# Two-tower recurrent MLP: 128 steps feeding a sigmoid back per row

A Trainium2 kernel in raw Bass, and a series of changes to it. Each change is traced through the code, then its result is given.

The kernel runs 128 recurrent steps over a batch of 512, split into two column groups of 256 for the flat tower. The tensor engine does the matmuls into PSUM, the scalar engine adds some biases and applies the sigmoid, and the vector engine does the residual sums and each leaky step as the maximum of 0.2x and x. The path tower does not depend on the fed-back `delta`, so a prologue and the `ahead1` and `ahead2` arguments run it one or two steps early through shared buffers such as `p_t1` and `p_t2`. Inputs and first-layer weights are split into a high and a low float32r part, and the sync queue loads each step's slice into `x_split` and stores `delta` three steps behind the loads. All order across engines comes from counting semaphores, most of them raised once per step.

## The reference

~~~python
import numpy as np
import jax
import jax.numpy as jnp
def _softmax(x, axis=-1):
    return jax.nn.softmax(x, axis=axis)
def _gelu(x):
    return jax.nn.gelu(x, approximate=True)
def _silu(x):
    return jax.nn.silu(x)
def _sigmoid(x):
    return jax.nn.sigmoid(x)
def _layernorm(x, axis=-1, eps=1e-05):
    m = jnp.mean(x, axis=axis, keepdims=True)
    v = jnp.var(x, axis=axis, keepdims=True)
    return (x - m) / jnp.sqrt(v + eps)
def _scatter_add(tgt, idx, src, axis=0):
    return tgt.at[idx].add(src)
def _segment_sum(src, seg, n):
    return jax.ops.segment_sum(src, seg, n)
kernel_name = 'mk_rec_standalone_d1_rec_r8_79db5d'
def setup_inputs(seed: int=0):
    np.random.seed(seed)
    _w = jnp.asarray
    def _rec_inputs():
        import jax
        import jax.numpy as jnp
        _rk = jax.random.key(seed)
        r_feats = -0.000596345 + 1.00056 * jax.random.normal(jax.random.fold_in(_rk, 1), (512, 128, 12), jnp.float32)
        return r_feats
    r_feats = _rec_inputs()
    def _L0_rec_setup():
        import jax, jax.numpy as jnp
        import numpy as np
        B, N, HID = (256, 128, 128)
        N_FLAT, N_PATH = (4, 8)
        DELTA_IDX = 3
        NEG = 0.2
        def _leaky(x):
            return jnp.where(x >= 0, x, NEG * x)
        def _tower(x, w_in, b_in, blocks):
            h = _leaky(x @ w_in + b_in)
            for w1, b1, w2, b2 in blocks:
                h = _leaky(_leaky(h @ w1 + b1) @ w2 + b2 + h)
            return h
        key = jax.random.key(seed)
        ks = iter(jax.random.split(key, 32))
        def W(i, o):
            return jax.random.normal(next(ks), (i, o), jnp.float32) / np.float32(np.sqrt(i))
        def bvec(o):
            return jax.random.normal(next(ks), (o,), jnp.float32) * 0.01
        inp = {'feats': jax.random.normal(next(ks), (B, N, N_FLAT + N_PATH), jnp.float32)}
        inp.update(fw_in=W(N_FLAT, HID), fb_in=bvec(HID), fr1_w1=W(HID, HID), fr1_b1=bvec(HID), fr1_w2=W(HID, HID), fr1_b2=bvec(HID), fr2_w1=W(HID, HID), fr2_b1=bvec(HID), fr2_w2=W(HID, HID), fr2_b2=bvec(HID))
        inp.update(pw_in=W(N_PATH, HID), pb_in=bvec(HID), pr1_w1=W(HID, HID), pr1_b1=bvec(HID), pr1_w2=W(HID, HID), pr1_b2=bvec(HID), pr2_w1=W(HID, HID), pr2_b1=bvec(HID), pr2_w2=W(HID, HID), pr2_b2=bvec(HID))
        inp.update(cw1=W(2 * HID, HID), cb1=bvec(HID), cw2=W(HID, 1), cb2=bvec(1))
        return inp
    _L0_rec_all = _L0_rec_setup()
    _L0_rec_in = {k: v for k, v in _L0_rec_all.items() if k in ('fw_in', 'fb_in', 'fr1_w1', 'fr1_b1', 'fr1_w2', 'fr1_b2', 'fr2_w1', 'fr2_b1', 'fr2_w2', 'fr2_b2', 'pw_in', 'pb_in', 'pr1_w1', 'pr1_b1', 'pr1_w2', 'pr1_b2', 'pr2_w1', 'pr2_b1', 'pr2_w2', 'pr2_b2', 'cw1', 'cb1', 'cw2', 'cb2')}
    del _L0_rec_all
    return {'r_feats': r_feats, 'L0_rec_fw_in': _L0_rec_in['fw_in'], 'L0_rec_fb_in': _L0_rec_in['fb_in'], 'L0_rec_fr1_w1': _L0_rec_in['fr1_w1'], 'L0_rec_fr1_b1': _L0_rec_in['fr1_b1'], 'L0_rec_fr1_w2': _L0_rec_in['fr1_w2'], 'L0_rec_fr1_b2': _L0_rec_in['fr1_b2'], 'L0_rec_fr2_w1': _L0_rec_in['fr2_w1'], 'L0_rec_fr2_b1': _L0_rec_in['fr2_b1'], 'L0_rec_fr2_w2': _L0_rec_in['fr2_w2'], 'L0_rec_fr2_b2': _L0_rec_in['fr2_b2'], 'L0_rec_pw_in': _L0_rec_in['pw_in'], 'L0_rec_pb_in': _L0_rec_in['pb_in'], 'L0_rec_pr1_w1': _L0_rec_in['pr1_w1'], 'L0_rec_pr1_b1': _L0_rec_in['pr1_b1'], 'L0_rec_pr1_w2': _L0_rec_in['pr1_w2'], 'L0_rec_pr1_b2': _L0_rec_in['pr1_b2'], 'L0_rec_pr2_w1': _L0_rec_in['pr2_w1'], 'L0_rec_pr2_b1': _L0_rec_in['pr2_b1'], 'L0_rec_pr2_w2': _L0_rec_in['pr2_w2'], 'L0_rec_pr2_b2': _L0_rec_in['pr2_b2'], 'L0_rec_cw1': _L0_rec_in['cw1'], 'L0_rec_cb1': _L0_rec_in['cb1'], 'L0_rec_cw2': _L0_rec_in['cw2'], 'L0_rec_cb2': _L0_rec_in['cb2']}
def reference(r_feats, L0_rec_fw_in, L0_rec_fb_in, L0_rec_fr1_w1, L0_rec_fr1_b1, L0_rec_fr1_w2, L0_rec_fr1_b2, L0_rec_fr2_w1, L0_rec_fr2_b1, L0_rec_fr2_w2, L0_rec_fr2_b2, L0_rec_pw_in, L0_rec_pb_in, L0_rec_pr1_w1, L0_rec_pr1_b1, L0_rec_pr1_w2, L0_rec_pr1_b2, L0_rec_pr2_w1, L0_rec_pr2_b1, L0_rec_pr2_w2, L0_rec_pr2_b2, L0_rec_cw1, L0_rec_cb1, L0_rec_cw2, L0_rec_cb2):
    import jax
    import jax.numpy as jnp
    def _L0_rec_ref(feats, fw_in, fb_in, fr1_w1, fr1_b1, fr1_w2, fr1_b2, fr2_w1, fr2_b1, fr2_w2, fr2_b2, pw_in, pb_in, pr1_w1, pr1_b1, pr1_w2, pr1_b2, pr2_w1, pr2_b1, pr2_w2, pr2_b2, cw1, cb1, cw2, cb2):
        import jax, jax.numpy as jnp
        import numpy as np
        B, N, HID = (256, 128, 128)
        N_FLAT, N_PATH = (4, 8)
        DELTA_IDX = 3
        NEG = 0.2
        def _leaky(x):
            return jnp.where(x >= 0, x, NEG * x)
        def _tower(x, w_in, b_in, blocks):
            h = _leaky(x @ w_in + b_in)
            for w1, b1, w2, b2 in blocks:
                h = _leaky(_leaky(h @ w1 + b1) @ w2 + b2 + h)
            return h
        batch, n, _ = feats.shape
        flat_blocks = [(fr1_w1, fr1_b1, fr1_w2, fr1_b2), (fr2_w1, fr2_b1, fr2_w2, fr2_b2)]
        path_blocks = [(pr1_w1, pr1_b1, pr1_w2, pr1_b2), (pr2_w1, pr2_b1, pr2_w2, pr2_b2)]
        def step(prev_delta, xk):
            fk, k = xk
            d = jnp.where(k == 0, fk[:, DELTA_IDX], jax.lax.stop_gradient(prev_delta))
            fk = fk.at[:, DELTA_IDX].set(d)
            fe = _tower(fk[:, :N_FLAT], fw_in, fb_in, flat_blocks)
            pe = _tower(fk[:, N_FLAT:], pw_in, pb_in, path_blocks)
            h = _leaky(jnp.concatenate([fe, pe], axis=-1) @ cw1 + cb1)
            delta = jax.nn.sigmoid(h @ cw2 + cb2)[:, 0]
            return (delta, delta)
        xs = (jnp.swapaxes(feats, 0, 1), jnp.arange(n))
        _, deltas = jax.lax.scan(step, jnp.zeros((batch,), feats.dtype), xs)
        return jnp.swapaxes(deltas, 0, 1)
    y = _L0_rec_ref(r_feats, L0_rec_fw_in, L0_rec_fb_in, L0_rec_fr1_w1, L0_rec_fr1_b1, L0_rec_fr1_w2, L0_rec_fr1_b2, L0_rec_fr2_w1, L0_rec_fr2_b1, L0_rec_fr2_w2, L0_rec_fr2_b2, L0_rec_pw_in, L0_rec_pb_in, L0_rec_pr1_w1, L0_rec_pr1_b1, L0_rec_pr1_w2, L0_rec_pr1_b2, L0_rec_pr2_w1, L0_rec_pr2_b1, L0_rec_pr2_w2, L0_rec_pr2_b2, L0_rec_cw1, L0_rec_cb1, L0_rec_cw2, L0_rec_cb2)
    return y
_drawn_inputs = setup_inputs
def setup_inputs(seed=0):
    import zlib
    import numpy as np
    out = dict(_drawn_inputs(seed))
    spreads = {}
    factors = {'L0_rec_fb_in': 23.907,
     'L0_rec_fr1_b1': 46.548,
     'L0_rec_fr1_b2': 32.406,
     'L0_rec_fr2_b1': 8.0,
     'L0_rec_fr2_b2': 8.0,
     'L0_rec_pb_in': 25.603,
     'L0_rec_pr1_b1': 32.746,
     'L0_rec_pr1_b2': 30.726,
     'L0_rec_pr2_b1': 35.856,
     'L0_rec_pr2_b2': 31.703,
     'L0_rec_cb1': 30.625}
    for name, (base, spread) in spreads.items():
        noise = np.random.default_rng([zlib.crc32(name.encode()), seed]).standard_normal(out[name].shape)
        drawn = base * np.exp(spread * noise) if base else spread * noise
        out[name] = jnp.asarray(drawn.astype(out[name].dtype))
    for name, factor in factors.items():
        out[name] = (out[name] * factor).astype(out[name].dtype)
    return out
~~~

## The kernel

This version passes the check below.

~~~python
import numpy as np
import concourse.bass as bass
from concourse import mybir
from contextlib import ExitStack
STEPS, BATCH, FEATS, HID = 128, 512, 12, 128
N_FLAT, DELTA = 4, 3
NEG = 0.2
GROUPS = 2
G = BATCH // GROUPS
QUAD = 32
CHUNKS = 4
CHUNK_STEPS = STEPS // CHUNKS
CHUNK_COLS = CHUNK_STEPS * FEATS * BATCH // 128
AHEAD = 3
HIDDEN = ["fr1_w1", "fr1_w2", "fr2_w1", "fr2_w2", "pr1_w1", "pr1_w2", "pr2_w1", "pr2_w2"]
BIASES = ["fr1_b1", "fr1_b2", "fr2_b1", "fr2_b2", "pr1_b1", "pr1_b2", "pr2_b1", "pr2_b2", "cb1", "cb2"]
def build(nc, x, x_hi, x_lo, w, out):
    fp32, fp32r = mybir.dt.float32, mybir.dt.float32r
    ALU, ACT = mybir.AluOpType, mybir.ActivationFunctionType
    ctx = ExitStack()
    with ctx:
        def sb(name, shape, dt=fp32):
            return ctx.enter_context(nc.sbuf_tensor(name, shape, dt))
        def bank(name):
            return ctx.enter_context(nc.psum_tensor(name, [128, 512], fp32))
        def sem(name):
            return ctx.enter_context(nc.semaphore(name))
        def per_group(name):
            return [sem(f"{name}_{g}") for g in range(GROUPS)]
        hidden = {n: sb(n, [HID, HID]) for n in HIDDEN}
        comb_flat, comb_path = sb("comb_flat", [HID, HID]), sb("comb_path", [HID, HID])
        bias = {n: sb(n + "_col", [HID, 1]) for n in BIASES}
        cw2_col, cw2_rep = sb("cw2_col", [HID, 1]), sb("cw2_rep", [HID, HID])
        delta_w = sb("delta_w", [HID, 1])
        in_raw = {t: sb(f"in_raw_{t}", [128, HID]) for t in "fp"}
        in_split = {t: sb(f"in_split_{t}", [128, HID], fp32r) for t in "fp"}
        chunk_x = [sb(f"chunk_x{c}", [128, CHUNK_COLS]) for c in range(CHUNKS)]
        chunk_hi = [sb(f"chunk_hi{c}", [128, CHUNK_COLS], fp32r) for c in range(CHUNKS)]
        chunk_lo = [sb(f"chunk_lo{c}", [128, CHUNK_COLS], fp32r) for c in range(CHUNKS)]
        x_split = [sb(f"x_split{p}", [128, BATCH], fp32r) for p in range(2)]
        p_in, p_mid1, p_mid2 = sb("p_in", [HID, BATCH]), sb("p_mid1", [HID, BATCH]), sb("p_mid2", [HID, BATCH])
        p_t1, p_t2 = sb("p_t1", [HID, BATCH]), sb("p_t2", [HID, BATCH])
        p_sum1, p_sum2 = sb("p_sum1", [HID, BATCH]), sb("p_sum2", [HID, BATCH])
        p_res1 = [sb(f"p_res1_{p}", [HID, BATCH]) for p in range(2)]
        p_res2 = [sb(f"p_res2_{p}", [HID, BATCH]) for p in range(2)]
        f_t, f_in, f_mid1, f_mid2, f_res1, f_res2, head = (
            [sb(f"{n}_{g}", [HID, G]) for g in range(GROUPS)]
            for n in ("f_t", "f_in", "f_mid1", "f_mid2", "f_res1", "f_res2", "head"))
        delta = [sb(f"delta{p}", [HID, BATCH]) for p in range(2)]
        ps_flat = [bank(f"ps_flat{g}") for g in range(GROUPS)]
        ps_head = [bank(f"ps_head{g}") for g in range(GROUPS)]
        ps_path1, ps_path2 = bank("ps_path1"), bank("ps_path2")
        def layer(b, g):
            return b[g][:, 0:G]
        def second(b, g):
            return b[g][:, G:2 * G]
        def cols(t, g):
            return t[:, g * G:(g + 1) * G]
        s_pads, s_in_zero, s_in_loaded, s_w_loaded, s_b_loaded = (
            sem("s_pads"), sem("s_in_zero"), sem("s_in_loaded"), sem("s_w_loaded"), sem("s_b_loaded"))
        s_in_hi, s_in_split, s_cw2, s_delta0 = sem("s_in_hi"), sem("s_in_split"), sem("s_cw2"), sem("s_delta0")
        s_chunk_loaded, s_chunk_hi, s_chunk_split, s_chunk_stored = (
            [sem(f"{n}{c}") for c in range(CHUNKS)]
            for n in ("s_chunk_loaded", "s_chunk_hi", "s_chunk_split", "s_chunk_stored"))
        s_x_loaded = [sem(f"s_x_loaded{p}") for p in range(2)]
        s_stored = sem("s_stored")
        s_p_in_mm, s_p_in_t, s_p_in_h, s_p1a_mm, s_p1a_t, s_p1a_h, s_p1b_mm, s_p1b_t, s_p1b_h = (sem(n) for n in (
            "s_p_in_mm", "s_p_in_t", "s_p_in_h", "s_p1a_mm", "s_p1a_t", "s_p1a_h", "s_p1b_mm", "s_p1b_t", "s_p1b_h"))
        s_p2a_mm, s_p2a_t, s_p2a_h, s_p2b_mm, s_p2b_t, s_p2b_h = (sem(n) for n in (
            "s_p2a_mm", "s_p2a_t", "s_p2a_h", "s_p2b_mm", "s_p2b_t", "s_p2b_h"))
        s_f_in_mm, s_f_in_t, s_f_in_h, s_f1a_mm, s_f1a_t, s_f1a_h, s_f1b_mm, s_f1b_t, s_f1b_h = (
            per_group(n) for n in ("s_f_in_mm", "s_f_in_t", "s_f_in_h", "s_f1a_mm", "s_f1a_t", "s_f1a_h",
                                   "s_f1b_mm", "s_f1b_t", "s_f1b_h"))
        s_f2a_mm, s_f2a_t, s_f2a_h, s_f2b_mm, s_f2b_t, s_f2b_h = (
            per_group(n) for n in ("s_f2a_mm", "s_f2a_t", "s_f2a_h", "s_f2b_mm", "s_f2b_t", "s_f2b_h"))
        s_head_mm, s_head_t, s_head_h, s_out_mm, s_delta = (
            per_group(n) for n in ("s_head_mm", "s_head_t", "s_head_h", "s_out_mm", "s_delta"))
        N_W, N_B, N_IN = 16 * (len(HIDDEN) + 2), 16 * (len(BIASES) + 2), 16 * 16
        x_rows = x.rearrange("s f b -> (s f b)").rearrange("(r n) -> r n", n=CHUNK_COLS)
        hi_rows = x_hi.rearrange("s f b -> (s f b)").rearrange("(r n) -> r n", n=CHUNK_COLS)
        lo_rows = x_lo.rearrange("s f b -> (s f b)").rearrange("(r n) -> r n", n=CHUNK_COLS)
        block = ctx.enter_context(nc.Block())
        def over_steps(eng, step):
            step(0, 0, True, True)
            step(1, 1, True, True)
            with eng.Fori(2, STEPS - 3, 2) as k:
                step(k, 0, True, True)
                step(k + 1, 1, True, True)
            step(STEPS - 2, 0, False, True)
            step(STEPS - 1, 1, False, False)
        @block.sync
        def _(sp):
            def load_x(k, par):
                if not (isinstance(k, int) and k < 2):
                    sp.wait_ge(s_p_in_mm, k - 1)
                    for g in range(GROUPS):
                        sp.wait_ge(s_f_in_mm[g], k - 1)
                for q, part in enumerate((x_hi, x_hi, x_lo, x_lo)):
                    sp.dma_start(x_split[par][q * QUAD:q * QUAD + FEATS, :].bitcast(fp32),
                                 part[bass.ds(k, 1), :, :].rearrange("a f b -> (a f) b")).then_inc(s_x_loaded[par], 16)
            def store_delta(k, par):
                for g in range(GROUPS):
                    sp.wait_ge(s_delta[g], k + 1)
                sp.dma_start(out[bass.ds(k, 1), :], delta[par][0:1, :]).then_inc(s_stored, 16)
            def store_chunk(c):
                sp.wait_ge(s_chunk_split[c], 1)
                sp.dma_start(hi_rows[c * 128:(c + 1) * 128, :], chunk_hi[c][:, :].bitcast(fp32)).then_inc(s_chunk_stored[c], 16)
                sp.dma_start(lo_rows[c * 128:(c + 1) * 128, :], chunk_lo[c][:, :].bitcast(fp32)).then_inc(s_chunk_stored[c], 16)
            def load_chunk(c):
                sp.dma_start(chunk_x[c][:, :], x_rows[c * 128:(c + 1) * 128, :]).then_inc(s_chunk_loaded[c], 16)
            load_chunk(0)
            for n in HIDDEN:
                sp.dma_start(hidden[n][:, :], w[n]).then_inc(s_w_loaded, 16)
            sp.dma_start(comb_flat[:, :], w["cw1"][0:HID, :]).then_inc(s_w_loaded, 16)
            sp.dma_start(comb_path[:, :], w["cw1"][HID:2 * HID, :]).then_inc(s_w_loaded, 16)
            sp.dma_start(delta[1][:, :], x[0, DELTA:DELTA + 1, :].to_broadcast([HID, BATCH])).then_inc(s_delta0, 16)
            for c in range(1, CHUNKS):
                load_chunk(c)
            store_chunk(0)
            sp.wait_ge(s_pads, 2)
            for c in range(CHUNKS):
                sp.wait_ge(s_chunk_stored[c], 32)
                first = c * CHUNK_STEPS
                if c == 0:
                    for k in range(AHEAD):
                        load_x(k, k % 2)
                    store_first = AHEAD
                    for k in range(AHEAD, AHEAD + 1):
                        load_x(k, k % 2)
                        store_delta(k - AHEAD, (k - AHEAD) % 2)
                    first = AHEAD + 1
                    for later in range(1, CHUNKS):
                        store_chunk(later)
                with sp.Fori(first, (c + 1) * CHUNK_STEPS - 1, 2) as k:
                    for n in range(2):
                        load_x(k + n, n)
                        store_delta(k + n - AHEAD, 1 - n)
            for k in range(STEPS - AHEAD, STEPS):
                store_delta(k, k % 2)
            sp.wait_ge(s_stored, 16 * STEPS)
        @block.gpsimd
        def _(pool):
            for t in "fp":
                last = pool.memset(in_raw[t][:, :], 0.0)
            last.then_inc(s_in_zero, 1)
            for p in range(2):
                last = pool.memset(x_split[p][:, :].bitcast(fp32), 0.0)
            last.then_inc(s_pads, 1)
            pool.wait_ge(s_pads, 1)
            for p in range(2):
                last = pool.memset(x_split[p][0:2 * QUAD, :].bitcast(fp32), 1.0)
            last.then_inc(s_pads, 1)
            pool.wait_ge(s_pads, 2)
            for c in range(1, CHUNKS):
                pool.wait_ge(s_chunk_loaded[c], 16)
                pool.tensor_copy(chunk_hi[c][:, :], chunk_x[c][:, :]).then_inc(s_chunk_hi[c], 1)
                pool.wait_ge(s_chunk_hi[c], 1)
                pool.tensor_tensor(chunk_lo[c][:, :], chunk_x[c][:, :], chunk_hi[c][:, :].bitcast(fp32),
                                   ALU.subtract).then_inc(s_chunk_split[c], 1)
        @block.scalar
        def _(act):
            act.wait_ge(s_in_zero, 1)
            for q in range(4):
                r = q * QUAD
                act.dma_start(in_raw["f"][r:r + DELTA, :], w["fw_in"][0:DELTA, :]).then_inc(s_in_loaded, 16)
                act.dma_start(in_raw["p"][r + N_FLAT:r + FEATS, :], w["pw_in"]).then_inc(s_in_loaded, 16)
                act.dma_start(in_raw["f"][r + FEATS:r + FEATS + 1, :], w["fb_in"].rearrange("(a n) -> a n", a=1))\
                   .then_inc(s_in_loaded, 16)
                act.dma_start(in_raw["p"][r + FEATS:r + FEATS + 1, :], w["pb_in"].rearrange("(a n) -> a n", a=1))\
                   .then_inc(s_in_loaded, 16)
            for n in BIASES[:-1]:
                act.dma_start(bias[n][:, :], w[n].rearrange("(p a) -> p a", a=1)).then_inc(s_b_loaded, 16)
            act.dma_start(bias["cb2"][:, :], w["cb2"].rearrange("(p a) -> p a", a=1).to_broadcast([HID, 1]))\
               .then_inc(s_b_loaded, 16)
            act.dma_start(cw2_col[:, :], w["cw2"]).then_inc(s_b_loaded, 16)
            act.dma_start(delta_w[:, :], w["fw_in"][DELTA, :].rearrange("(p a) -> p a", a=1))\
               .then_inc(s_b_loaded, 16)
            act.preload_act_table(ACT.Sigmoid)
            act.wait_ge(s_b_loaded, N_B)
            def path_in(k):
                act.wait_ge(s_p_in_mm, k + 1)
                act.activation(p_t1[:, :], ps_path1[:, :], ACT.Identity).then_inc(s_p_in_t, 1)
            def path_1a(k):
                act.wait_ge(s_p1a_mm, k + 1)
                act.activation(p_t1[:, :], ps_path1[:, :], ACT.Identity,
                               bias=bias["pr1_b1"][:, :]).then_inc(s_p1a_t, 1)
            def path_2a(k):
                act.wait_ge(s_p2a_mm, k + 1)
                act.activation(p_t2[:, :], ps_path2[:, :], ACT.Identity,
                               bias=bias["pr2_b1"][:, :]).then_inc(s_p2a_t, 1)
            path_in(0)
            path_1a(0)
            path_in(1)
            path_2a(0)
            path_1a(1)
            def step(k, par, ahead1, ahead2):
                for g in range(GROUPS):
                    act.wait_ge(s_f1a_mm[g], k + 1)
                    act.activation(f_t[g][:, :], layer(ps_flat, g), ACT.Identity,
                                   bias=bias["fr1_b1"][:, :]).then_inc(s_f1a_t[g], 1)
                if ahead1:
                    path_in(k + 2)
                if ahead2:
                    path_2a(k + 1)
                for g in range(GROUPS):
                    act.wait_ge(s_f2a_mm[g], k + 1)
                    act.activation(f_t[g][:, :], layer(ps_flat, g), ACT.Identity,
                                   bias=bias["fr2_b1"][:, :]).then_inc(s_f2a_t[g], 1)
                if ahead1:
                    path_1a(k + 2)
                for g in range(GROUPS):
                    act.wait_ge(s_head_mm[g], k + 1)
                    act.activation(f_t[g][:, :], layer(ps_head, g), ACT.Identity,
                                   bias=bias["cb1"][:, :]).then_inc(s_head_t[g], 1)
                if not (isinstance(k, int) and k < 1):
                    act.wait_ge(s_stored, 16 * k)
                for g in range(GROUPS):
                    act.wait_ge(s_out_mm[g], k + 1)
                    act.activation(cols(delta[par], g), second(ps_head, g), ACT.Sigmoid,
                                   bias=bias["cb2"][:, :]).then_inc(s_delta[g], 1)
            over_steps(act, step)
        @block.vector
        def _(dve):
            dve.wait_ge(s_chunk_loaded[0], 16)
            dve.tensor_copy(chunk_hi[0][:, :], chunk_x[0][:, :]).then_inc(s_chunk_hi[0], 1)
            dve.wait_ge(s_chunk_hi[0], 1)
            dve.tensor_tensor(chunk_lo[0][:, :], chunk_x[0][:, :], chunk_hi[0][:, :].bitcast(fp32),
                              ALU.subtract).then_inc(s_chunk_split[0], 1)
            dve.wait_ge(s_in_loaded, N_IN)
            for t in "fp":
                dve.tensor_copy(in_split[t][:, :], in_raw[t][:, :]).then_inc(s_in_hi, 1)
            dve.wait_ge(s_in_hi, 2)
            for t in "fp":
                for q in (1, 3):
                    rows = slice(q * QUAD, (q + 1) * QUAD)
                    dve.tensor_tensor(in_split[t][rows, :], in_raw[t][rows, :],
                                      in_split[t][rows, :].bitcast(fp32), ALU.subtract).then_inc(s_in_split, 1)
            dve.wait_ge(s_b_loaded, N_B)
            dve.tensor_copy(cw2_rep[:, :], cw2_col[:, :].to_broadcast([HID, HID])).then_inc(s_cw2, 1)
            def leaky(dst, src):
                return dve.scalar_tensor_tensor(dst, src, NEG, src, ALU.mult, ALU.max)
            def path_in(k):
                dve.wait_ge(s_p_in_t, k + 1)
                leaky(p_in[:, :], p_t1[:, :]).then_inc(s_p_in_h, 1)
            def path_1a(k):
                dve.wait_ge(s_p1a_t, k + 1)
                leaky(p_mid1[:, :], p_t1[:, :]).then_inc(s_p1a_h, 1)
            def path_1b(k, par):
                dve.wait_ge(s_p1b_mm, k + 1)
                dve.scalar_tensor_tensor(p_sum1[:, :], ps_path1[:, :], bias["pr1_b2"][:, :], p_in[:, :],
                                         ALU.add, ALU.add).then_inc(s_p1b_t, 1)
                dve.wait_ge(s_p1b_t, k + 1)
                leaky(p_res1[par][:, :], p_sum1[:, :]).then_inc(s_p1b_h, 1)
            def path_2a(k):
                dve.wait_ge(s_p2a_t, k + 1)
                leaky(p_mid2[:, :], p_t2[:, :]).then_inc(s_p2a_h, 1)
            def path_2b(k, par):
                dve.wait_ge(s_p2b_mm, k + 1)
                dve.scalar_tensor_tensor(p_sum2[:, :], ps_path2[:, :], bias["pr2_b2"][:, :], p_res1[par][:, :],
                                         ALU.add, ALU.add).then_inc(s_p2b_t, 1)
                dve.wait_ge(s_p2b_t, k + 1)
                leaky(p_res2[par][:, :], p_sum2[:, :]).then_inc(s_p2b_h, 1)
            path_in(0)
            path_1a(0)
            path_1b(0, 0)
            path_in(1)
            path_2a(0)
            path_1a(1)
            path_2b(0, 0)
            path_1b(1, 1)
            dve.wait_ge(s_delta0, 16)
            def flat_in(k, par, g):
                dve.wait_ge(s_f_in_mm[g], k + 1)
                if not (isinstance(k, int) and k < 1):
                    dve.wait_ge(s_delta[g], k)
                dve.scalar_tensor_tensor(f_t[g][:, :], cols(delta[1 - par], g), delta_w[:, :],
                                         second(ps_flat, g), ALU.mult, ALU.add).then_inc(s_f_in_t[g], 1)
                dve.wait_ge(s_f_in_t[g], k + 1)
                leaky(f_in[g][:, :], f_t[g][:, :]).then_inc(s_f_in_h[g], 1)
            def flat_mid(k, g, t_done, dst, done):
                dve.wait_ge(t_done[g], k + 1)
                leaky(dst[g][:, :], f_t[g][:, :]).then_inc(done[g], 1)
            def flat_res(k, g, mm_done, b, old, t_done, dst, done):
                dve.wait_ge(mm_done[g], k + 1)
                dve.scalar_tensor_tensor(f_t[g][:, :], layer(ps_flat, g), bias[b][:, :], old[g][:, :],
                                         ALU.add, ALU.add).then_inc(t_done[g], 1)
                dve.wait_ge(t_done[g], k + 1)
                leaky(dst[g][:, :], f_t[g][:, :]).then_inc(done[g], 1)
            def step(k, par, ahead1, ahead2):
                for g in range(GROUPS):
                    flat_in(k, par, g)
                for g in range(GROUPS):
                    flat_mid(k, g, s_f1a_t, f_mid1, s_f1a_h)
                if ahead1:
                    path_in(k + 2)
                for g in range(GROUPS):
                    flat_res(k, g, s_f1b_mm, "fr1_b2", f_in, s_f1b_t, f_res1, s_f1b_h)
                if ahead2:
                    path_2a(k + 1)
                for g in range(GROUPS):
                    flat_mid(k, g, s_f2a_t, f_mid2, s_f2a_h)
                if ahead1:
                    path_1a(k + 2)
                for g in range(GROUPS):
                    flat_res(k, g, s_f2b_mm, "fr2_b2", f_res1, s_f2b_t, f_res2, s_f2b_h)
                if ahead2:
                    path_2b(k + 1, 1 - par)
                for g in range(GROUPS):
                    flat_mid(k, g, s_head_t, head, s_head_h)
                if ahead1:
                    path_1b(k + 2, par)
            over_steps(dve, step)
        @block.tensor
        def _(pe):
            def half(name, bank_, src, g):
                return pe.matmul(cols(bank_, g), hidden[name][:, :], cols(src, g), start=True, stop=True)
            def path_in(k, par):
                pe.wait_ge(s_x_loaded[par], 32 * k + (64 if par == 0 else 32))
                if not (isinstance(k, int) and k < 1):
                    pe.wait_ge(s_p1b_t, k)
                pe.matmul(ps_path1[:, :], in_split["p"][:, :], x_split[par][:, :],
                          start=True, stop=True).then_inc(s_p_in_mm, 1)
            def path_1a(k):
                pe.wait_ge(s_p_in_h, k + 1)
                half("pr1_w1", ps_path1, p_in, 0)
                half("pr1_w1", ps_path1, p_in, 1).then_inc(s_p1a_mm, 1)
            def path_1b(k):
                pe.wait_ge(s_p1a_h, k + 1)
                half("pr1_w2", ps_path1, p_mid1, 0)
                half("pr1_w2", ps_path1, p_mid1, 1).then_inc(s_p1b_mm, 1)
            def path_2a_first(k, par):
                pe.wait_ge(s_p1b_h, k + 1)
                if not (isinstance(k, int) and k < 1):
                    pe.wait_ge(s_p2b_t, k)
                half("pr2_w1", ps_path2, p_res1[par], 0)
            def path_2a_second(par):
                half("pr2_w1", ps_path2, p_res1[par], 1).then_inc(s_p2a_mm, 1)
            def path_2b(k):
                pe.wait_ge(s_p2a_h, k + 1)
                half("pr2_w2", ps_path2, p_mid2, 0)
                half("pr2_w2", ps_path2, p_mid2, 1).then_inc(s_p2b_mm, 1)
            def features(g, par):
                pe.matmul(second(ps_flat, g), in_split["f"][:, :], cols(x_split[par], g),
                          start=True, stop=True).then_inc(s_f_in_mm[g], 1)
            def combine_path(k, par, g):
                pe.wait_ge(s_p2b_h, k + 1)
                pe.matmul(layer(ps_head, g), comb_path[:, :], cols(p_res2[par], g), start=True, stop=False)
            def flat(k, g, ready, name, src, done):
                pe.wait_ge(ready[g], k + 1)
                pe.matmul(layer(ps_flat, g), hidden[name][:, :], src[g][:, :],
                          start=True, stop=True).then_inc(done[g], 1)
            pe.wait_ge(s_in_split, 4)
            path_in(0, 0)
            pe.wait_ge(s_w_loaded, N_W)
            path_1a(0)
            path_1b(0)
            path_in(1, 1)
            path_2a_first(0, 0)
            path_2a_second(0)
            path_1a(1)
            path_2b(0)
            for g in range(GROUPS):
                features(g, 0)
            path_1b(1)
            pe.wait_ge(s_cw2, 1)
            def step(k, par, ahead1, ahead2):
                for g in range(GROUPS):
                    flat(k, g, s_f_in_h, "fr1_w1", f_in, s_f1a_mm)
                if ahead1:
                    path_in(k + 2, par)
                if ahead2:
                    path_2a_first(k + 1, 1 - par)
                for g in range(GROUPS):
                    flat(k, g, s_f1a_h, "fr1_w2", f_mid1, s_f1b_mm)
                if ahead2:
                    path_2a_second(1 - par)
                combine_path(k, par, 0)
                for g in range(GROUPS):
                    flat(k, g, s_f1b_h, "fr2_w1", f_res1, s_f2a_mm)
                combine_path(k, par, 1)
                if ahead1:
                    path_1a(k + 2)
                for g in range(GROUPS):
                    flat(k, g, s_f2a_h, "fr2_w2", f_mid2, s_f2b_mm)
                if ahead2:
                    path_2b(k + 1)
                for g in range(GROUPS):
                    pe.wait_ge(s_f2b_h[g], k + 1)
                    pe.matmul(layer(ps_head, g), comb_flat[:, :], f_res2[g][:, :],
                              start=False, stop=True).then_inc(s_head_mm[g], 1)
                if ahead2:
                    for g in range(GROUPS):
                        features(g, 1 - par)
                for g in range(GROUPS):
                    pe.wait_ge(s_head_h[g], k + 1)
                    pe.matmul(second(ps_head, g), cw2_rep[:, :], head[g][:, :],
                              start=True, stop=True).then_inc(s_out_mm[g], 1)
                if ahead1:
                    path_1b(k + 2)
            over_steps(pe, step)
def kernel(**inputs):
    import concourse.bacc as bacc
    from concourse.bass_utils import run_bass_kernel_spmd
    nc = bacc.Bacc("TRN2", target_bir_lowering=False, num_devices=1)
    x_host = np.ascontiguousarray(np.transpose(inputs["r_feats"], (1, 2, 0)))
    arrays = {"x": x_host}
    x = nc.dram_tensor("x", x_host.shape, mybir.dt.float32, kind="ExternalInput").ap()
    w = {}
    for name in inputs:
        if name != "r_feats":
            short = name.replace("L0_rec_", "")
            arrays["in_" + short] = np.ascontiguousarray(inputs[name])
            w[short] = nc.dram_tensor("in_" + short, arrays["in_" + short].shape, mybir.dt.float32,
                                      kind="ExternalInput").ap()
    out = nc.dram_tensor("out", (STEPS, BATCH), mybir.dt.float32, kind="ExternalOutput").ap()
    x_hi = nc.dram_tensor("x_hi", x_host.shape, mybir.dt.float32, kind="Internal").ap()
    x_lo = nc.dram_tensor("x_lo", x_host.shape, mybir.dt.float32, kind="Internal").ap()
    build(nc, x, x_hi, x_lo, w, out)
    result = run_bass_kernel_spmd(nc, [arrays], core_ids=[0])
    return np.ascontiguousarray(np.transpose(result.results[0]["out"], (1, 0)))
~~~

## The check

Each version is built for the chip and then run in the instruction-level simulator with its race detector on. The run must end, and the outputs must be finite and agree with the reference within bounds. A version can fail by a data race (a PSUM bank conflict among them), a semaphore race, a deadlock, NaN or inf, wrong values, a read of memory that it has not written, or a refusal by the build. The simulator fills memory that was never written with NaN and refuses most reads of bytes that still belong to an earlier tile.

## Change 1, to the kernel above

~~~diff
--- before.py
+++ after.py
@@ -40,7 +40,6 @@
         x_split = [sb(f"x_split{p}", [128, BATCH], fp32r) for p in range(2)]
         p_in, p_mid1, p_mid2 = sb("p_in", [HID, BATCH]), sb("p_mid1", [HID, BATCH]), sb("p_mid2", [HID, BATCH])
         p_t1, p_t2 = sb("p_t1", [HID, BATCH]), sb("p_t2", [HID, BATCH])
-        p_sum1, p_sum2 = sb("p_sum1", [HID, BATCH]), sb("p_sum2", [HID, BATCH])
         p_res1 = [sb(f"p_res1_{p}", [HID, BATCH]) for p in range(2)]
         p_res2 = [sb(f"p_res2_{p}", [HID, BATCH]) for p in range(2)]
         f_t, f_in, f_mid1, f_mid2, f_res1, f_res2, head = (
@@ -81,9 +80,7 @@
         lo_rows = x_lo.rearrange("s f b -> (s f b)").rearrange("(r n) -> r n", n=CHUNK_COLS)
         block = ctx.enter_context(nc.Block())
         def over_steps(eng, step):
-            step(0, 0, True, True)
-            step(1, 1, True, True)
-            with eng.Fori(2, STEPS - 3, 2) as k:
+            with eng.Fori(0, STEPS - 3, 2) as k:
                 step(k, 0, True, True)
                 step(k + 1, 1, True, True)
             step(STEPS - 2, 0, False, True)
@@ -212,8 +209,7 @@
                     act.wait_ge(s_head_mm[g], k + 1)
                     act.activation(f_t[g][:, :], layer(ps_head, g), ACT.Identity,
                                    bias=bias["cb1"][:, :]).then_inc(s_head_t[g], 1)
-                if not (isinstance(k, int) and k < 1):
-                    act.wait_ge(s_stored, 16 * k)
+                act.wait_ge(s_stored, 16 * k)
                 for g in range(GROUPS):
                     act.wait_ge(s_out_mm[g], k + 1)
                     act.activation(cols(delta[par], g), second(ps_head, g), ACT.Sigmoid,
@@ -247,19 +243,19 @@
                 leaky(p_mid1[:, :], p_t1[:, :]).then_inc(s_p1a_h, 1)
             def path_1b(k, par):
                 dve.wait_ge(s_p1b_mm, k + 1)
-                dve.scalar_tensor_tensor(p_sum1[:, :], ps_path1[:, :], bias["pr1_b2"][:, :], p_in[:, :],
+                dve.scalar_tensor_tensor(p_t1[:, :], ps_path1[:, :], bias["pr1_b2"][:, :], p_in[:, :],
                                          ALU.add, ALU.add).then_inc(s_p1b_t, 1)
                 dve.wait_ge(s_p1b_t, k + 1)
-                leaky(p_res1[par][:, :], p_sum1[:, :]).then_inc(s_p1b_h, 1)
+                leaky(p_res1[par][:, :], p_t1[:, :]).then_inc(s_p1b_h, 1)
             def path_2a(k):
                 dve.wait_ge(s_p2a_t, k + 1)
                 leaky(p_mid2[:, :], p_t2[:, :]).then_inc(s_p2a_h, 1)
             def path_2b(k, par):
                 dve.wait_ge(s_p2b_mm, k + 1)
-                dve.scalar_tensor_tensor(p_sum2[:, :], ps_path2[:, :], bias["pr2_b2"][:, :], p_res1[par][:, :],
+                dve.scalar_tensor_tensor(p_t2[:, :], ps_path2[:, :], bias["pr2_b2"][:, :], p_res1[par][:, :],
                                          ALU.add, ALU.add).then_inc(s_p2b_t, 1)
                 dve.wait_ge(s_p2b_t, k + 1)
-                leaky(p_res2[par][:, :], p_sum2[:, :]).then_inc(s_p2b_h, 1)
+                leaky(p_res2[par][:, :], p_t2[:, :]).then_inc(s_p2b_h, 1)
             path_in(0)
             path_1a(0)
             path_1b(0, 0)
@@ -271,8 +267,7 @@
             dve.wait_ge(s_delta0, 16)
             def flat_in(k, par, g):
                 dve.wait_ge(s_f_in_mm[g], k + 1)
-                if not (isinstance(k, int) and k < 1):
-                    dve.wait_ge(s_delta[g], k)
+                dve.wait_ge(s_delta[g], k)
                 dve.scalar_tensor_tensor(f_t[g][:, :], cols(delta[1 - par], g), delta_w[:, :],
                                          second(ps_flat, g), ALU.mult, ALU.add).then_inc(s_f_in_t[g], 1)
                 dve.wait_ge(s_f_in_t[g], k + 1)
~~~

The change removes `p_sum1` and `p_sum2`, so `path_1b` and `path_2b` keep their sums in `p_t1` and `p_t2`, starts the `over_steps` loop at 0, and drops two first-step guards. Two things are to be checked: whether `path_1b`'s `leaky` has finished reading `p_t1` before the next `path_in` activation writes it, and whether `path_2b`'s `leaky` has finished reading `p_t2` before the next `path_2a` activation writes it.

In the prologue the scalar queue holds `path_in(0)`, `path_1a(0)`, `path_in(1)`. `path_in(1)` writes `p_t1` behind one wait, `s_p_in_mm` at 2. The second increment comes from the tensor engine's `path_in(1, 1)`, which waits for `s_x_loaded[1]` at 64 and for `s_p1b_t` at 1. On the vector engine `path_1b(0, 0)` writes its sum into `p_t1` and raises `s_p1b_t` to 1. Its `leaky` starts on that same count, reads `p_t1` and raises only `s_p1b_h`.

One count therefore releases both the `leaky` and the matmul that leads to the activation. Nothing on that path waits for `s_p1b_h`, so the activation may overwrite `p_t1` while `leaky` reads it.

For `p_t2`, the matmuls before activation `path_2a(j)` wait for `s_p1b_h` at j + 1, raised by the `leaky` of `path_1b(j)`. The vector queue, a strict FIFO, holds `path_2b(j - 1)` ahead of that in the prologue and in each loop step. `p_t2` is ordered; `p_t1` is a data race.

Verdict: it fails with a data race.

Result: the version failed with a data race.

~~~text
RaceCondition: Single-core race (core 0)
WRITE(p_t1) without proper synchronization with prior op READ(p_t1) which is DVE instruction #13, but this WRITE is only synchronized with DVE instructions through #12.
Prior Instruction I-512 : DVE TensorScalarPtr wait:S[s_p1b_t]>=1 out=[dt.float32@p_res1_0_set:[[512, 128], [1, 512]]] in=[dt.float32@p_t1_set:[[512, 128], [1, 512]], 0.2, dt.float32@p_t1_set:[[512, 128], [1, 512]]] op0=AluOpType.mult reverse0=False op1=AluOpType.max reverse1=False apply_transpose=False is_tensor_scalar_addr=False is_scalar_tensor_tensor=True is_tensor_tensor_scan=False negate_second_output=False  update:S[s_p1b_h]++1
[cut]
~~~

## Change 2, to the kernel above

~~~diff
--- before.py
+++ after.py
@@ -81,9 +81,7 @@
         lo_rows = x_lo.rearrange("s f b -> (s f b)").rearrange("(r n) -> r n", n=CHUNK_COLS)
         block = ctx.enter_context(nc.Block())
         def over_steps(eng, step):
-            step(0, 0, True, True)
-            step(1, 1, True, True)
-            with eng.Fori(2, STEPS - 3, 2) as k:
+            with eng.Fori(0, STEPS - 3, 2) as k:
                 step(k, 0, True, True)
                 step(k + 1, 1, True, True)
             step(STEPS - 2, 0, False, True)
@@ -212,8 +210,7 @@
                     act.wait_ge(s_head_mm[g], k + 1)
                     act.activation(f_t[g][:, :], layer(ps_head, g), ACT.Identity,
                                    bias=bias["cb1"][:, :]).then_inc(s_head_t[g], 1)
-                if not (isinstance(k, int) and k < 1):
-                    act.wait_ge(s_stored, 16 * k)
+                act.wait_ge(s_stored, 16 * k)
                 for g in range(GROUPS):
                     act.wait_ge(s_out_mm[g], k + 1)
                     act.activation(cols(delta[par], g), second(ps_head, g), ACT.Sigmoid,
@@ -256,10 +253,10 @@
                 leaky(p_mid2[:, :], p_t2[:, :]).then_inc(s_p2a_h, 1)
             def path_2b(k, par):
                 dve.wait_ge(s_p2b_mm, k + 1)
-                dve.scalar_tensor_tensor(p_sum2[:, :], ps_path2[:, :], bias["pr2_b2"][:, :], p_res1[par][:, :],
+                dve.scalar_tensor_tensor(p_t2[:, :], ps_path2[:, :], bias["pr2_b2"][:, :], p_res1[par][:, :],
                                          ALU.add, ALU.add).then_inc(s_p2b_t, 1)
                 dve.wait_ge(s_p2b_t, k + 1)
-                leaky(p_res2[par][:, :], p_sum2[:, :]).then_inc(s_p2b_h, 1)
+                leaky(p_res2[par][:, :], p_t2[:, :]).then_inc(s_p2b_h, 1)
             path_in(0)
             path_1a(0)
             path_1b(0, 0)
@@ -271,8 +268,7 @@
             dve.wait_ge(s_delta0, 16)
             def flat_in(k, par, g):
                 dve.wait_ge(s_f_in_mm[g], k + 1)
-                if not (isinstance(k, int) and k < 1):
-                    dve.wait_ge(s_delta[g], k)
+                dve.wait_ge(s_delta[g], k)
                 dve.scalar_tensor_tensor(f_t[g][:, :], cols(delta[1 - par], g), delta_w[:, :],
                                          second(ps_flat, g), ALU.mult, ALU.add).then_inc(s_f_in_t[g], 1)
                 dve.wait_ge(s_f_in_t[g], k + 1)
~~~

The change starts the `over_steps` loop at 0 in place of two peeled steps, makes the waits on `s_stored` and `s_delta` unconditional, and lets `path_2b` keep its sum in `p_t2`. Two things are to be checked: whether the waits and the `delta[1]` seed are right for a loop pass with `k` equal to 0, and whether `path_2b`'s `leaky` has read `p_t2` before the next `path_2a` activation writes it.

`eng.Fori(0, STEPS - 3, 2)` gives `k` the 63 values 0, 2, ..., 124, so it covers steps 0 to 125, and the two calls after it cover 126 and 127. With `k` at 0, `act.wait_ge(s_stored, 16 * k)` and `dve.wait_ge(s_delta[g], k)` ask for 0, which a fresh counter satisfies. That step has `par` 0 and reads `delta[1]`. One DMA fills all of `delta[1]` from `x[0, DELTA:DELTA + 1, :]`, and `dve.wait_ge(s_delta0, 16)` stands before the loop. Step 1 asks for `s_delta[g]` at 1, raised by step 0's sigmoid.

The activation `path_2a(j)` writes `p_t2` after `s_p2a_mm` reaches j + 1. The matmuls behind that count start in `path_2a_first`, which waits for `s_p1b_h` at j + 1, raised by the `leaky` of `path_1b(j)`.

The vector queue is strict FIFO and puts `path_2b(0, 0)` ahead of `path_1b(1, 1)`, and in each loop step `path_2b(k + 1, 1 - par)` ahead of `path_1b(k + 2, par)`. The read of `p_t2` by `path_2b(j - 1)` therefore precedes the write.

Verdict: it passes the check.

Result: the version passed the check.

## Change 3, on top of change 2

~~~diff
--- before.py
+++ after.py
@@ -81,7 +81,7 @@
         lo_rows = x_lo.rearrange("s f b -> (s f b)").rearrange("(r n) -> r n", n=CHUNK_COLS)
         block = ctx.enter_context(nc.Block())
         def over_steps(eng, step):
-            with eng.Fori(0, STEPS - 3, 2) as k:
+            with eng.Fori(0, STEPS - 2, 2) as k:
                 step(k, 0, True, True)
                 step(k + 1, 1, True, True)
             step(STEPS - 2, 0, False, True)
@@ -94,7 +94,7 @@
                     for g in range(GROUPS):
                         sp.wait_ge(s_f_in_mm[g], k - 1)
                 for q, part in enumerate((x_hi, x_hi, x_lo, x_lo)):
-                    sp.dma_start(x_split[par][q * QUAD:q * QUAD + FEATS, :].bitcast(fp32),
+                    sp.dma_start(x_split[par][q * QUAD:q * QUAD + FEATS, :],
                                  part[bass.ds(k, 1), :, :].rearrange("a f b -> (a f) b")).then_inc(s_x_loaded[par], 16)
             def store_delta(k, par):
                 for g in range(GROUPS):
@@ -102,8 +102,8 @@
                 sp.dma_start(out[bass.ds(k, 1), :], delta[par][0:1, :]).then_inc(s_stored, 16)
             def store_chunk(c):
                 sp.wait_ge(s_chunk_split[c], 1)
-                sp.dma_start(hi_rows[c * 128:(c + 1) * 128, :], chunk_hi[c][:, :].bitcast(fp32)).then_inc(s_chunk_stored[c], 16)
-                sp.dma_start(lo_rows[c * 128:(c + 1) * 128, :], chunk_lo[c][:, :].bitcast(fp32)).then_inc(s_chunk_stored[c], 16)
+                sp.dma_start(hi_rows[c * 128:(c + 1) * 128, :], chunk_hi[c][:, :]).then_inc(s_chunk_stored[c], 16)
+                sp.dma_start(lo_rows[c * 128:(c + 1) * 128, :], chunk_lo[c][:, :]).then_inc(s_chunk_stored[c], 16)
             def load_chunk(c):
                 sp.dma_start(chunk_x[c][:, :], x_rows[c * 128:(c + 1) * 128, :]).then_inc(s_chunk_loaded[c], 16)
             load_chunk(0)
@@ -115,7 +115,7 @@
             for c in range(1, CHUNKS):
                 load_chunk(c)
             store_chunk(0)
-            sp.wait_ge(s_pads, 2)
+            sp.wait_ge(s_pads, 1)
             for c in range(CHUNKS):
                 sp.wait_ge(s_chunk_stored[c], 32)
                 first = c * CHUNK_STEPS
@@ -129,7 +129,7 @@
                     first = AHEAD + 1
                     for later in range(1, CHUNKS):
                         store_chunk(later)
-                with sp.Fori(first, (c + 1) * CHUNK_STEPS - 1, 2) as k:
+                with sp.Fori(first, (c + 1) * CHUNK_STEPS, 2) as k:
                     for n in range(2):
                         load_x(k + n, n)
                         store_delta(k + n - AHEAD, 1 - n)
@@ -210,7 +210,8 @@
                     act.wait_ge(s_head_mm[g], k + 1)
                     act.activation(f_t[g][:, :], layer(ps_head, g), ACT.Identity,
                                    bias=bias["cb1"][:, :]).then_inc(s_head_t[g], 1)
-                act.wait_ge(s_stored, 16 * k)
+                if not (isinstance(k, int) and k < 1):
+                    act.wait_ge(s_stored, 16 * k)
                 for g in range(GROUPS):
                     act.wait_ge(s_out_mm[g], k + 1)
                     act.activation(cols(delta[par], g), second(ps_head, g), ACT.Sigmoid,
@@ -244,10 +245,10 @@
                 leaky(p_mid1[:, :], p_t1[:, :]).then_inc(s_p1a_h, 1)
             def path_1b(k, par):
                 dve.wait_ge(s_p1b_mm, k + 1)
-                dve.scalar_tensor_tensor(p_sum1[:, :], ps_path1[:, :], bias["pr1_b2"][:, :], p_in[:, :],
+                dve.scalar_tensor_tensor(p_t1[:, :], ps_path1[:, :], bias["pr1_b2"][:, :], p_in[:, :],
                                          ALU.add, ALU.add).then_inc(s_p1b_t, 1)
                 dve.wait_ge(s_p1b_t, k + 1)
-                leaky(p_res1[par][:, :], p_sum1[:, :]).then_inc(s_p1b_h, 1)
+                leaky(p_res1[par][:, :], p_t1[:, :]).then_inc(s_p1b_h, 1)
             def path_2a(k):
                 dve.wait_ge(s_p2a_t, k + 1)
                 leaky(p_mid2[:, :], p_t2[:, :]).then_inc(s_p2a_h, 1)
@@ -409,8 +410,8 @@
             w[short] = nc.dram_tensor("in_" + short, arrays["in_" + short].shape, mybir.dt.float32,
                                       kind="ExternalInput").ap()
     out = nc.dram_tensor("out", (STEPS, BATCH), mybir.dt.float32, kind="ExternalOutput").ap()
-    x_hi = nc.dram_tensor("x_hi", x_host.shape, mybir.dt.float32, kind="Internal").ap()
-    x_lo = nc.dram_tensor("x_lo", x_host.shape, mybir.dt.float32, kind="Internal").ap()
+    x_hi = nc.dram_tensor("x_hi", x_host.shape, mybir.dt.float32r, kind="Internal").ap()
+    x_lo = nc.dram_tensor("x_lo", x_host.shape, mybir.dt.float32r, kind="Internal").ap()
     build(nc, x, x_hi, x_lo, w, out)
     result = run_bass_kernel_spmd(nc, [arrays], core_ids=[0])
     return np.ascontiguousarray(np.transpose(result.results[0]["out"], (1, 0)))
~~~

The change makes `x_hi` and `x_lo` float32r and drops the DMA bitcasts, lowers the `s_pads` wait to 1, moves `path_1b`'s sum to `p_t1`, raises two loop ends, and restores a guard. Two things are to be checked: whether the sync queue may issue DMAs with float32r on both sides, and whether the remaining waits order all conflicting accesses to `x_split` and `p_t1`.

The sync block is traced first. Its early DMAs, `load_chunk(0)`, the weights, the `delta[1]` seed and the `load_chunk(c)` of the other chunks, move float32 to float32. Then `store_chunk(0)` issues `sp.dma_start(hi_rows[c * 128:(c + 1) * 128, :], chunk_hi[c][:, :])`. `chunk_hi` is allocated as `fp32r`, `hi_rows` is a view of `x_hi`, now float32r, and no bitcast remains. The Trainium skill's page "DMA: Bandwidth & Descriptors" says that a float32r source is read as float32, so a float32r destination always counts as a cast, and that casting DMAs are allowed only from GpSimd, enforced at build time. The sync queue may not issue this DMA, and the build refuses it.

The waits hold two more faults. `s_pads` at 1 covers only the zero memsets, while the memsets of 1.0 over rows 0 to 63 of `x_split` raise it to 2; `load_x` writes rows 0 to 11 and 32 to 43 among them. In the prologue, activation `path_in(1)` follows `s_p1b_t` at 1, not the `leaky` that reads `p_t1`. Both are races of a run, and the build ends before any run starts.

Verdict: the build refuses it.

Result: the version was refused by the build.

~~~text
ValueError: only gpsimd can initiate dmas that cast (dtypes that differ, or float32r to float32r), but attempted to cast in_=AP(tensor=SBTensorHandle(name='chunk_hi0', shape=VecI64([128, 1536]), dtype=dt.float32r, base_partition=0, manual_sbuf_range=None, manual_base_name=None, donated_from=None), offset=0, ap=[[1536, 128], [1, 1536]], const_val=None, runtime_checks=(), dep_tracking_offset=None) to out=AP(tensor=DRamTensorHandle(name='x_hi', shape=VecI64([128, 12, 512]), dtype=dt.float32r, base_partition=0, manual_sbuf_range=None, manual_base_name=None, donated_from=None), offset=0, ap=[[1536, 128], [1, 1536]], const_val=None, runtime_checks=(), dep_tracking_offset=None)
  line 415, in kernel: build(nc, x, x_hi, x_lo, w, out)
  line 89, in build: @block.sync
  line 117, in _: store_chunk(0)
[cut]
~~~

## Change 4, on top of change 2

~~~diff
--- before.py
+++ after.py
@@ -253,10 +253,10 @@
                 leaky(p_mid2[:, :], p_t2[:, :]).then_inc(s_p2a_h, 1)
             def path_2b(k, par):
                 dve.wait_ge(s_p2b_mm, k + 1)
-                dve.scalar_tensor_tensor(p_t2[:, :], ps_path2[:, :], bias["pr2_b2"][:, :], p_res1[par][:, :],
+                dve.scalar_tensor_tensor(p_sum2[:, :], ps_path2[:, :], bias["pr2_b2"][:, :], p_res1[par][:, :],
                                          ALU.add, ALU.add).then_inc(s_p2b_t, 1)
                 dve.wait_ge(s_p2b_t, k + 1)
-                leaky(p_res2[par][:, :], p_t2[:, :]).then_inc(s_p2b_h, 1)
+                leaky(p_res2[par][:, :], p_sum2[:, :]).then_inc(s_p2b_h, 1)
             path_in(0)
             path_1a(0)
             path_1b(0, 0)
~~~

The change makes `path_2b` write its sum to `p_sum2` again and read it from there, leaving `p_t2` to `path_2a` alone. Two things are to be checked: whether each `path_2b` sum is written to `p_sum2` only after the previous `leaky` has read it, and whether the scalar engine's `path_2a` writes `p_t2` only after the vector engine's previous `path_2a` has read it.

Both `p_sum2` accesses are on the vector engine: in `path_2b` the sum writes it and raises `s_p2b_t`, then `leaky` waits for that count, reads it and raises `s_p2b_h`. On the tensor engine step `k` runs `combine_path(k, par, 0)`, which waits for `s_p2b_h` at k + 1, before it runs `path_2b(k + 1)`. The next sum waits for `s_p2b_mm` at k + 2, which only those later matmuls supply. So the sum of step k + 1 is written after the `leaky` of step `k` has finished with `p_sum2`.

The scalar engine's `path_2a(k + 1)` waits for `s_p2a_mm` at k + 2. The matmul that raises it follows `path_2a_first(k + 1, 1 - par)`, whose wait on `s_p2b_t` is for k + 1. That count means the sum of `path_2b(k)` is done. The sum had waited for `s_p2b_mm` at k + 1, and its matmuls for `s_p2a_h` at k + 1, which the vector engine's `path_2a(k)` raises on completing its read of `p_t2`. The chain closes for every step, and the prologue's `path_2a(0)` has no earlier reader.

Verdict: it passes the check.

Result: the version passed the check.

## Change 5, on top of change 2

~~~diff
--- before.py
+++ after.py
@@ -81,7 +81,9 @@
         lo_rows = x_lo.rearrange("s f b -> (s f b)").rearrange("(r n) -> r n", n=CHUNK_COLS)
         block = ctx.enter_context(nc.Block())
         def over_steps(eng, step):
-            with eng.Fori(0, STEPS - 3, 2) as k:
+            step(0, 0, True, True)
+            step(1, 1, True, True)
+            with eng.Fori(2, STEPS - 3, 2) as k:
                 step(k, 0, True, True)
                 step(k + 1, 1, True, True)
             step(STEPS - 2, 0, False, True)
@@ -244,10 +246,10 @@
                 leaky(p_mid1[:, :], p_t1[:, :]).then_inc(s_p1a_h, 1)
             def path_1b(k, par):
                 dve.wait_ge(s_p1b_mm, k + 1)
-                dve.scalar_tensor_tensor(p_sum1[:, :], ps_path1[:, :], bias["pr1_b2"][:, :], p_in[:, :],
+                dve.scalar_tensor_tensor(p_t1[:, :], ps_path1[:, :], bias["pr1_b2"][:, :], p_in[:, :],
                                          ALU.add, ALU.add).then_inc(s_p1b_t, 1)
                 dve.wait_ge(s_p1b_t, k + 1)
-                leaky(p_res1[par][:, :], p_sum1[:, :]).then_inc(s_p1b_h, 1)
+                leaky(p_res1[par][:, :], p_t1[:, :]).then_inc(s_p1b_h, 1)
             def path_2a(k):
                 dve.wait_ge(s_p2a_t, k + 1)
                 leaky(p_mid2[:, :], p_t2[:, :]).then_inc(s_p2a_h, 1)
~~~

The change peels steps 0 and 1 out of the `over_steps` loop again and makes `path_1b` keep its sum in `p_t1` instead of `p_sum1`. Two things are to be checked: whether the unguarded waits on `s_stored` and `s_delta[g]` are legal and satisfiable with a constant 0, and whether `path_1b`'s `leaky` has finished reading `p_t1` before the next `path_in` activation writes it, prologue included.

`step(0, 0, True, True)` passes the Python integer 0, so `act.wait_ge(s_stored, 16 * k)` and `dve.wait_ge(s_delta[g], k)` become waits for 0. Both semaphores start at 0 and only rise, so neither wait holds the step. `step(1, 1, True, True)` asks for 16 and 1, which store 0 and step 0's sigmoid supply. The first place is closed.

In `path_1b(0, 0)` the vector engine writes the sum into `p_t1` and raises `s_p1b_t` to 1. Its `leaky` waits for that 1, reads `p_t1` into `p_res1[0]` and raises `s_p1b_h`. The tensor engine's `path_in(1, 1)` also waits for `s_p1b_t` at 1, beside `s_x_loaded[1]` at 64, and raises `s_p_in_mm` to 2.

The scalar queue's third prologue entry, `path_in(1)`, needs only that 2 and then writes all of `p_t1`. Its two predecessors are `path_in(0)` and `path_1a(0)`, which lie before the sum. Nothing it waits on follows the `leaky`, so its write and the `leaky`'s read of `p_t1` are unordered: a data race in the prologue.

Verdict: it fails with a data race.

Result: the version failed with a data race.

~~~text
RaceCondition: Single-core race (core 0)
WRITE(p_t1) without proper synchronization with prior op READ(p_t1) which is DVE instruction #13, but this WRITE is only synchronized with DVE instructions through #12.
Prior Instruction I-558 : DVE TensorScalarPtr wait:S[s_p1b_t]>=1 out=[dt.float32@p_res1_0_set:[[512, 128], [1, 512]]] in=[dt.float32@p_t1_set:[[512, 128], [1, 512]], 0.2, dt.float32@p_t1_set:[[512, 128], [1, 512]]] op0=AluOpType.mult reverse0=False op1=AluOpType.max reverse1=False apply_transpose=False is_tensor_scalar_addr=False is_scalar_tensor_tensor=True is_tensor_tensor_scan=False negate_second_output=False  update:S[s_p1b_h]++1
[cut]
~~~

## Change 6, to the kernel above

~~~diff
--- before.py
+++ after.py
@@ -212,8 +212,7 @@
                     act.wait_ge(s_head_mm[g], k + 1)
                     act.activation(f_t[g][:, :], layer(ps_head, g), ACT.Identity,
                                    bias=bias["cb1"][:, :]).then_inc(s_head_t[g], 1)
-                if not (isinstance(k, int) and k < 1):
-                    act.wait_ge(s_stored, 16 * k)
+                act.wait_ge(s_stored, 16 * k)
                 for g in range(GROUPS):
                     act.wait_ge(s_out_mm[g], k + 1)
                     act.activation(cols(delta[par], g), second(ps_head, g), ACT.Sigmoid,
@@ -256,10 +255,10 @@
                 leaky(p_mid2[:, :], p_t2[:, :]).then_inc(s_p2a_h, 1)
             def path_2b(k, par):
                 dve.wait_ge(s_p2b_mm, k + 1)
-                dve.scalar_tensor_tensor(p_sum2[:, :], ps_path2[:, :], bias["pr2_b2"][:, :], p_res1[par][:, :],
+                dve.scalar_tensor_tensor(p_t2[:, :], ps_path2[:, :], bias["pr2_b2"][:, :], p_res1[par][:, :],
                                          ALU.add, ALU.add).then_inc(s_p2b_t, 1)
                 dve.wait_ge(s_p2b_t, k + 1)
-                leaky(p_res2[par][:, :], p_sum2[:, :]).then_inc(s_p2b_h, 1)
+                leaky(p_res2[par][:, :], p_t2[:, :]).then_inc(s_p2b_h, 1)
             path_in(0)
             path_1a(0)
             path_1b(0, 0)
~~~

The change makes the scalar engine's wait on `s_stored` unconditional and lets `path_2b` keep its sum in `p_t2` instead of `p_sum2`. Two things are to be checked: whether `path_2b`'s `leaky` has finished reading `p_t2` before the next `path_2a` activation writes it, and whether the wait on `s_stored` for 0 in the first step is accepted and met at once.

`p_t2` now has two writers, the scalar engine's `path_2a` and the vector engine's `path_2b` sum. Activation `path_2a(j)` waits for `s_p2a_mm` at j + 1, and the matmuls behind that count start in `path_2a_first`, after `s_p1b_h` has reached j + 1. The `leaky` of `path_1b(j)` raises that count. On the vector queue, a strict FIFO, `path_2b(0, 0)` stands ahead of `path_1b(1, 1)`, and `path_2b(k + 1, 1 - par)` ahead of `path_1b(k + 2, par)` in each step with `ahead1` true. The `leaky` of `path_2b(j - 1)` has therefore read `p_t2` before activation j writes it.

In the other direction the sum of `path_2b(j)` waits for `s_p2b_mm` at j + 1. Its matmuls wait for `s_p2a_h` at j + 1, raised once the vector engine has read the activation out of `p_t2`.

`step(0, 0, True, True)` turns the wait on `s_stored` into one for 0. The semaphore starts at 0 and each `store_delta` adds 16, so the wait is met at once. Step 1 asks for 16, step 127 for 2032.

Verdict: it passes the check.

Result: the version passed the check.
